# A change to a kernel

A Trainium2 kernel in raw Bass. Each change is traced through the code before it is run; then its result is given, and at the end why.

## The inputs

From the reference program:

~~~python
kernel_name = 'mk_adaln_d2_jaxref_r8_69e230'
~~~

The reference program's inputs, by name, type and shape:

~~~text
L0_attn_x: float32 [1, 2048, 128]
L0_attn_norm_w: float32 [128]
L0_attn_in_proj_w: float32 [512, 128]
L0_attn_conv_w: float32 [256, 1, 4]
L0_attn_conv_b: float32 [256]
L0_attn_x_proj_w: float32 [96, 256]
L0_attn_dt_proj_w: float32 [256, 64]
L0_attn_dt_proj_b: float32 [256]
L0_attn_A_log: float32 [256, 16]
L0_attn_D: float32 [256]
L0_attn_out_proj_w: float32 [128, 256]
L0_ffn_n1_w: float32 [128]
L0_ffn_n2_w: float32 [128]
L0_ffn_wq: float32 [128, 128]
L0_ffn_wk: float32 [128, 128]
L0_ffn_wv: float32 [128, 128]
L0_ffn_wo: float32 [128, 128]
L0_ffn_qn_w: float32 [8]
L0_ffn_kn_w: float32 [8]
L0_ffn_gate_w: float32 [4, 128]
L0_ffn_e0_up: float32 [256, 128]
L0_ffn_e0_down: float32 [128, 256]
L0_ffn_e1_w1: float32 [256, 128]
L0_ffn_e1_w2: float32 [256, 128]
L0_ffn_e1_down: float32 [128, 256]
L0_ffn_e2_l1: float32 [256, 128]
L0_ffn_e2_l2: float32 [256, 256]
L0_ffn_e2_l3: float32 [256, 256]
L0_ffn_e2_l4: float32 [128, 256]
L0_ffn_e3_down: float32 [128, 128]
L0_ffn_e3_up: float32 [256, 128]
L0_ffn_e3_out: float32 [128, 256]
L0_c: float32 [1, 128]
L0_wmod: float32 [128, 768]
L1_attn_encoder_query: float32 [8, 128, 16]
L1_attn_encoder_value: float32 [8, 128, 16]
L1_attn_mn_w1: float32 [128, 64]
L1_attn_mn_b1: float32 [64]
L1_attn_mn_w2: float32 [64, 128]
L1_attn_mn_b2: float32 [128]
L1_attn_base_metric: float32 [8, 16]
L1_attn_decoder: float32 [128, 128]
L1_attn_hebbian_U: float32 [8, 16, 4]
L1_attn_hebbian_V: float32 [8, 4, 16]
L1_ffn_w_gate: float32 [352, 128]
L1_ffn_w_up: float32 [352, 128]
L1_ffn_w_down: float32 [128, 352]
L1_c: float32 [1, 128]
L1_wmod: float32 [128, 768]
~~~

## The kernel

This version passes the check below. Parts that the changes do not touch are left out, as marked.

~~~python
from contextlib import ExitStack
import numpy as np
import concourse.bass as bass
from concourse import mybir
F32 = mybir.dt.float32
BF16 = mybir.dt.bfloat16
I32 = mybir.dt.int32
ALU = mybir.AluOpType
ACT = mybir.ActivationFunctionType
AX = mybir.AxisListType
P = 128
T = 2048
C = 128
NT = T // P
NCH = 4
CH = T // NCH
DI = 256
NST = 16
NCONV = 4
# ... lines 20 to 25 stand in the diff
NG = HEADS // GH
MZ = 32
MC = C - MZ
VW = 32
KSC = 9 * HD
KSTK = KSC + 3
RANGE = 40.0
NH1 = 8
E1 = C // NH1
PAD = 64
TP = PAD + T
BQ = 32
NB = T // BQ
WK = 96
KD = 6 * E1 + 6
NGR = 32
NEG = -1.0e30
ARENA = 30800
FI = 352
FB = 16
FC = (128, 128, 96)
def weight_columns():
    packs = [
        [("c0", 1), ("c1", 1), ("wmod0", 768), ("wmod1", 768), ("ident", P), ("norm_w", 1)],
        [("in_proj", 2 * DI), ("conv_w", 8), ("conv_b", 2), ("x_proj", 2 * XD), ("dt_proj", DI),
         ("dt_b", 2), ("A_log", 2 * NST), ("D", 2), ("out_proj", 2 * C)],
        [("n1", 1), ("n2", 1), ("wqkv", 3 * C), ("wo", MC), ("qn", 1), ("kn", 1), ("gate", 4),
         ("tri", P), ("lower4", 16), ("qkn_rows", 2 * HD)],
        [("e0_up", 256), ("e0_down", 2 * MC), ("e1_w1", 256), ("e1_w2", 256), ("e1_down", 2 * MC),
         ("e2_l1", 256), ("e2_l2", 512), ("e2_l3", 512), ("e2_l4", 2 * MC),
         ("e3_down", 128), ("e3_up", 256), ("e3_out", 2 * MC)],
        [("encq", C), ("encv", C), ("mn_w1", 64), ("mn_b1", 1), ("mn_w2", C), ("mn_b2", 1),
         ("base", 1), ("decoder", C), ("heb_u", C), ("heb_v", C), ("band", 4 * WK),
         ("hsel", NH1), ("hblk", C), ("parity", 2), ("w_gate", 3 * C), ("w_up", 3 * C), ("w_down", FI)],
    ]
    cols, widths = {}, []
    for n, pack in enumerate(packs):
        at = 0
# ... lines 64 to 68 left out
class Chain:
    def __init__(self, engine, semaphore):
        self.engine, self.semaphore, self.count = engine, semaphore, 0
    def __call__(self, instruction):
        self.count += 1
        instruction.then_inc(self.semaphore, 1)
        self.engine.wait_ge(self.semaphore, self.count)
def adaln_layers_kernel(nc, x_dram, pack_dram, out_dram):
    cols, widths = weight_columns()
    ctx = ExitStack()
    with ctx:
# ... lines 80 to 82 left out
        def sem(name):
            if name not in sems:
                sems[name] = ctx.enter_context(nc.semaphore(name))
            return sems[name]
        ps = ctx.enter_context(nc.psum_tensor("ps", [P, 8 * 512], F32))
        def bank(n, width=512, at=0):
            return ps[:, n * 512 + at:n * 512 + at + width]
# ... lines 90 to 106 left out
        ms = sb("ms", [P, NT])
        rms = sb("rms", [P, NT])
        mhalf = sb("mhalf", [P, NT])
        ident = w("ident")
        arena = sb("arena", [P, ARENA])
        class Arena:
            def __init__(self):
                self.at = 0
            def take(self, shape, dt=F32):
                n = int(np.prod(shape))
                words = n if dt != BF16 else (n + 1) // 2
                a = arena[:, self.at:self.at + words]
                self.at += words
                assert self.at <= ARENA, self.at
                if dt != F32:
                    a = a.bitcast(dt)
                if len(shape) == 2:
                    a = a.rearrange("p (a b) -> p a b", a=shape[0])
                elif len(shape) == 3:
                    a = a.rearrange("p (a b c) -> p a b c", a=shape[0], b=shape[1])
                return a
        shift_dram = nc.dram_tensor("shift_dram", (3, HEADS, T), BF16).ap()
        ones_dram = nc.dram_tensor("ones_dram", (3, NH1, TP), BF16).ap()
        block = ctx.enter_context(nc.Block())
        A = Arena()
        xs = A.take([2, T + NCONV - 1])
        u = A.take([2, T])
        gate_s = A.take([2, T])
        delta = A.take([2, T])
        du = A.take([2, T])
        bc_stack = A.take([T], BF16)
        bc_sel = A.take([2 * NST, P], BF16)
        neg_a = A.take([2 * NST])
        state = A.take([NST, 2])
        mark = A.at
        bc_parts = A.take([2, T], BF16)
        bc_rest = A.take([T])
# ... lines 144 to 152 stand in the diff
                v.bn_stats(stat[:, t, :], x[:, t, :]).then_inc(sem("stats"), 1)
            counts["stats"] += 4
            v.wait_ge(sem("stats"), counts["stats"])
            for t in range(4 * c, 4 * c + 4):
                v.bn_aggr(mv[:, t, :], stat[:, t, :]).then_inc(sem("aggr"), 1)
            counts["aggr"] += 4
            v.wait_ge(sem("aggr"), counts["aggr"])
            v.tensor_scalar(var[:, 4 * c:4 * c + 4], mv[:, 4 * c:4 * c + 4, 1], 1e-5, None, ALU.add)\
                .then_inc(sem("var_ready"), 1)
        def layernorm_rows(v, chain, c, out, layer=None, shift=None):
            counts["rstd"] += 1
            v.wait_ge(sem("rstd_ready"), counts["rstd"])
            for t in range(4 * c, 4 * c + 4):
                v.tensor_scalar(out[:, t, :], x[:, t, :], mv[:, t, 0:1], rstd[:, t:t + 1],
                                ALU.subtract, ALU.mult).then_inc(sem("centred" if layer is not None else "rows_ready"), 1)
            if layer is not None:
                counts["centred"] += 4
                v.wait_ge(sem("centred"), counts["centred"])
                o = out[:, 4 * c:4 * c + 4, :]
                chain(v.tensor_tensor(o, o, mod[:, layer, shift + 1, :].unsqueeze(1).to_broadcast([P, 4, C]), ALU.mult))
                i = v.tensor_tensor(o, o, mod[:, layer, shift, :].unsqueeze(1).to_broadcast([P, 4, C]), ALU.add)
                if layer == 0:
                    i.then_inc(sem("h_rows_ready"), 1)
                else:
                    chain(i)
        ROOTS = "abm"
        def squares_scalar(s, tag, c):
            s.wait_ge(sem("h_rows_ready"), NCH * ROOTS.index(tag) + c + 1)
            for t in range(4 * c, 4 * c + 4):
                s.activation(hn[:, t, :], h[:, t, :], ACT.Square, accum_out=ms[:, t:t + 1])\
                    .then_inc(sem("squares_ready"), 1)
        def rms_rows_scalar(s, tag, c):
            n = NCH * ROOTS.index(tag) + c + 1
            s.wait_ge(sem("squares_ready"), 4 * n)
            s.wait_ge(sem("rms_ready"), n)
            for t in range(4 * c, 4 * c + 4):
                s.activation(hn[:, t, :], h[:, t, :], ACT.Copy, scale=rms[:, t:t + 1]).then_inc(sem("rows_ready"), 1)
        counts_pool = {"var": 0}
        def rstd_pool(g, c):
            rows = slice(4 * c, 4 * c + 4)
            counts_pool["var"] += 1
            g.wait_ge(sem("var_ready"), counts_pool["var"])
            g.tensor_tensor(rstd[:, rows], var[:, rows], mhalf[:, rows], ALU.pow).then_inc(sem("rstd_ready"), 1)
        def rms_pool(g, tag, c, eps):
            rows = slice(4 * c, 4 * c + 4)
            n = NCH * ROOTS.index(tag) + c + 1
            g.wait_ge(sem("squares_ready"), 4 * n)
            g.tensor_scalar(ms[:, rows], ms[:, rows], 1.0 / C, eps, ALU.mult, ALU.add).then_inc(sem("ms_ready"), 1)
            g.wait_ge(sem("ms_ready"), n)
            g.tensor_tensor(rms[:, rows], ms[:, rows], mhalf[:, rows], ALU.pow).then_inc(sem("rms_ready"), 1)
        TURNS = "abomde"
        ROWS = {"a": 0, "b": 1, "m": 2, "d": 3, "e": 4}
        def cols_ready(engine, tag, chunks=NCH):
            engine.wait_ge(sem("cols_ready"), NCH * TURNS.index(tag) + chunks)
        def turn_scalar(s, tag, c, scale, bias=None, pad=0, at=None):
            s.wait_ge(sem("turned"), NCH * TURNS.index(tag) + c + 1)
            dst = hT[:, pad + c * CH:pad + (c + 1) * CH]
            b = bank(c if at is None else at)
            if bias is None:
                i = s.activation(dst, b, ACT.Copy, scale=scale)
            else:
                i = s.activation(dst, b, ACT.Identity, scale=scale, bias=bias)
            i.then_inc(sem("cols_ready"), 1)
        def turn_tensor(pe, tag, c, at=None):
            if tag == "o":
                pe.wait_ge(sem("attended"), (NG - 1) * NCH + c + 1)
            else:
                pe.wait_ge(sem("rows_ready"), NT * ROWS[tag] + 4 * (c + 1))
            for j in range(4):
                i = pe.transpose(bank(c if at is None else at, P, j * P), hn[:, 4 * c + j, :], ident)
# ... lines 223 to 228 stand in the diff
        PAIR_OF_ONES = float(np.frombuffer(np.uint32(0x3F803F80).tobytes(), np.float32)[0])
        MOD_BANK = (0, 6)
        MOD_COLS = 400
        def modulation_vector(v, chain, l):
            v.wait_ge(sem("mod_rows_ready"), l + 1)
            if l == 1:
                v.wait_ge(sem("mod_cols_ready"), 1)
            for part in range(2):
                chain(v.tensor_copy(mod[:, l, 3 * part:3 * part + 3, :].rearrange("p a b -> p (a b)"),
                                    bank(MOD_BANK[l] + part, 384)))
            if l == 1:
                chain(v.tensor_copy(modT[:, 0:1], bank(MOD_BANK[1], 1, MOD_COLS)))
                chain(v.tensor_scalar(modT[:, 1:2], bank(MOD_BANK[1], 1, MOD_COLS + 1), 1.0, None, ALU.add))
            v.tensor_scalar(mod[:, l, 1, :], mod[:, l, 1, :], 1.0, None, ALU.add).then_inc(sem("mod_copied"), 1)
            v.wait_ge(sem("mod_copied"), l + 1)
            chain(v.tensor_scalar(mod[:, l, 4, :], mod[:, l, 4, :], 1.0, None, ALU.add))
        def gates_vector(v, chain, l):
            sign, size = silu_b[:, 0, :], silu_b[:, 1, :]
            for n in (2, 5):
                chain(v.tensor_scalar(sign, mod[:, l, n, :], 0.0, 2.0, ALU.is_ge, ALU.mult))
                chain(v.scalar_tensor_tensor(size, mod[:, l, n, :], -1.0, mod[:, l, n, :], ALU.mult, ALU.max))
                chain(v.tensor_scalar(size, size, 0.25, None, ALU.max))
                chain(v.tensor_scalar(sign, sign, -1.0, None, ALU.add))
                chain(v.tensor_tensor(mod[:, l, n, :], sign, size, ALU.mult))
        def mamba_vector(v, chain):
            v.memset(mhalf[:, :], -0.5).then_inc(sem("mhalf_ready"), 1)
            v.memset(delta[:, 0, 0:ZEROS], 0.0).then_inc(sem("constants_made"), 1)
            v.memset(delta[:, 1, 0:ONES], PAIR_OF_ONES).then_inc(sem("constants_made"), 1)
            v.wait_ge(sem("silu_c_ready"), 1)
            for l in range(2):
                v.tensor_copy(silu_b[:, l, :], silu_c[:, l:l + 1].to_broadcast([P, P])).then_inc(sem("silu_b_ready"), 1)
            v.tensor_copy(identb[:, :], ident)
            v.wait_ge(sem("x_loaded"), 16)
            layernorm_stats(v, 0)
            modulation_vector(v, chain, 0)
            layernorm_stats(v, 1)
            for c in range(NCH):
                if c >= 1 and c + 1 < NCH:
# ... lines 267 to 270 left out
            v.memset(xs[:, :, 0:NCONV - 1], 0.0).then_inc(sem("xs_pad"), 1)
            v.wait_ge(sem("xs_pad"), 1)
            v.wait_ge(sem("pack1_loaded"), 16)
            conv = du
            def convolve(c):
                for k in range(NCONV):
                    for hf in range(2):
                        cw = w("conv_w", NCONV * hf + k, NCONV * hf + k + 1)
                        src = xs[:, hf, c * CH + k:(c + 1) * CH + k]
                        dst = conv[:, hf, c * CH:(c + 1) * CH]
                        if k == 0:
                            v.wait_ge(sem(f"xs_ready{hf}"), c + 1)
                            v.tensor_scalar(dst, src, cw, None, ALU.mult).then_inc(sem("conv_steps"), 1)
                        else:
                            v.wait_ge(sem("conv_steps"), 2 * NCONV * c + 2 * (k - 1) + hf + 1)
                            v.scalar_tensor_tensor(dst, src, cw, dst, ALU.mult, ALU.add).then_inc(sem("conv_steps"), 1)
            def split_bc(c):
                low = slice(DTR, XD)
                tok = slice(c * CH, (c + 1) * CH)
                v.wait_ge(sem("xdbl_ready"), c + 1)
                i = v.tensor_copy(bc_parts[low, 0, tok], bank(c % 2)[low, :])
                chain(i)
                chain(v.tensor_tensor(bc_rest[low, tok], bank(c % 2)[low, :], bc_parts[low, 0, tok], ALU.subtract))
                chain(v.tensor_copy(bc_parts[low, 1, tok], bc_rest[low, tok]))
                v.tensor_tensor(bc_stack[low, tok], bc_rest[low, tok], bc_parts[low, 1, tok], ALU.subtract)\
                    .then_inc(sem("bc_parts_ready"), 1)
            def absolute(c):
                tok = slice(c * CH, (c + 1) * CH)
                v.wait_ge(sem("z_ready"), 2 * c + 2)
                v.scalar_tensor_tensor(du[:, :, tok], delta[:, :, tok], -1.0, delta[:, :, tok], ALU.mult,
                                       ALU.max).then_inc(sem("abs_ready"), 1)
            for c in range(NCH - 1):
                convolve(c)
            split_bc(0)
            convolve(NCH - 1)
            for c in range(1, NCH):
                split_bc(c)
                absolute(c - 1)
            absolute(NCH - 1)
            gates_vector(v, chain, 1)
            for c in range(NCH):
                tok = slice(c * CH, (c + 1) * CH)
# ... lines 313 to 341 stand in the diff
                    heads_vector(v, chain, 0)
        def finish_vector(v, chain, c, n):
            tok = slice(c * CH, (c + 1) * CH)
            rows = slice(4 * c, 4 * c + 4)
            if n == GATE_AT:
                v.wait_ge(sem("read_summed"), NST * (c + 1))
                for hf in range(2):
                    chain(v.scalar_tensor_tensor(u[:, hf, tok], u[:, hf, tok], w("D", hf, hf + 1), bank(SUM_BANK + hf),
                                                 ALU.mult, ALU.add))
                    v.tensor_tensor(gate_s[:, hf, tok], u[:, hf, tok], gate_s[:, hf, tok],
                                    ALU.mult).then_inc(sem("gated_ready"), 1)
            if n == X_AT:
                v.wait_ge(sem("mamba_out_ready"), c + 1)
                po = bank(OUT_BANK).rearrange("p (t c) -> p t c", c=C)
                chain(v.tensor_tensor(hn[:, rows, :], po, h[:, rows, :], ALU.add))
                chain(v.tensor_tensor(hn[:, rows, :], hn[:, rows, :],
                                      mod[:, 0, 2, :].unsqueeze(1).to_broadcast([P, 4, C]), ALU.mult))
                chain(v.tensor_tensor(x[:, rows, :], x[:, rows, :], hn[:, rows, :], ALU.add))
                layernorm_stats(v, c)
            if n == NORM_AT:
                layernorm_rows(v, chain, c, h, 0, 3)
        def mamba_scalar(s, chain):
            s.wait_ge(sem("pack0_loaded"), 16)
            s.activation(silu_c[:, :], w("c0", 0, 2), ACT.Silu).then_inc(sem("silu_c_ready"), 1)
            for k in range(3):
                idc = w("ident", 32 * k, 32 * k + 32)[32 * k:32 * k + 32, :]
                s.activation(bc_sel[32 * k:32 * k + 32, :, :], idc.unsqueeze(2).to_broadcast([32, 32, P]), ACT.Copy)\
                    .then_inc(sem("bc_sel_ready"), 1)
            s.wait_ge(sem("pack1_loaded"), 16)
            s.wait_ge(sem("constants_stored"), 32)
            for c in range(NCH + 1):
                if c < NCH:
                    squares_scalar(s, "a", c)
                if c > 0:
                    rms_rows_scalar(s, "a", c - 1)
                    turn_scalar(s, "a", c - 1, w("norm_w"), at=(c - 1) % 2)
                if c > 1:
                    inproj_scalar(s, c - 2)
            inner_scalar(s, 0)
            inproj_scalar(s, NCH - 1)
            for c in range(1, NCH + 2):
                if c < NCH:
                    inner_scalar(s, c)
                if c <= NCH:
                    low_scalar(s, c - 1)
                if c >= 2:
                    z_scalar(s, c - 2)
            s.activation(neg_a[:, :], w("A_log"), ACT.Exp).then_inc(sem("exp_a_ready"), 1)
            s.wait_ge(sem("exp_a_ready"), 1)
            chain(s.mul(neg_a[:, :], neg_a[:, :], -1.0))
            for c in range(NCH):
                tok = slice(c * CH, (c + 1) * CH)
                s.wait_ge(sem("abs_ready"), c + 1)
                s.activation(du[:, :, tok], du[:, :, tok], ACT.Exp, scale=-1.0).then_inc(sem("exp_ready"), 1)
            for c in range(NCH):
                tok = slice(c * CH, (c + 1) * CH)
                s.wait_ge(sem("exp_ready"), c + 1)
                s.activation(du[:, :, tok], du[:, :, tok], ACT.Ln, bias=1.0).then_inc(sem("log_ready"), 1)
            def copy_b(it):
                s.wait_ge(sem("b_ready"), it + 1)
# ... lines 402 to 407 stand in the diff
            copy_b(1)
            for it in range(ITS):
                c, n = it // NST, it % NST
                tok = slice(c * TC, (c + 1) * TC)
                if n == 0:
                    s.wait_ge(sem("delta_ready"), c + 1)
                for hf in range(2):
                    if it >= 1:
                        s.wait_ge(sem("states_ready"), 2 * (it - 1) + hf + 1)
                    s.activation(bank(DECAY_BANK + hf), delta[:, hf, tok], ACT.Exp,
                                 scale=neg_a[:, NST * hf + n:NST * hf + n + 1]).then_inc(sem("decay_ready"), 1)
                if 0 < it <= ITS - NST:
# ... lines 420 to 425 stand in the diff
                if n == SQUARES_AT:
                    heads_scalar(s, 0)
                if n == RMS_AT:
                    heads_scalar(s, 1)
# ... lines 430 to 436 stand in the diff
                squares_scalar(s, "b", c)
            if n == RMS_AT:
                rms_rows_scalar(s, "b", c)
            if n == TURN_AT:
                turn_scalar(s, "b", c, w("n1"), at=OUT_BANK)
        def inner_scalar(s, c):
            tok = slice(c * CH, (c + 1) * CH)
            for hf in range(2):
                s.wait_ge(sem("conv_steps"), 2 * NCONV * c + 2 * (NCONV - 1) + hf + 1)
                s.activation(u[:, hf, tok], du[:, hf, tok], ACT.Silu, bias=w("conv_b", hf, hf + 1))\
                    .then_inc(sem("u_ready"), 1)
        def inproj_bank(c, m):
            return 2 + (4 * c + m) % 6
        def inproj_scalar(s, c):
            if c == 0:
                s.wait_ge(sem("xs_pad"), 1)
            for m in range(4):
                s.wait_ge(sem("inproj_ready"), 4 * c + m + 1)
                if m < 2:
                    at = NCONV - 1 + c * CH
                    s.activation(xs[:, m, at:at + CH], bank(inproj_bank(c, m)), ACT.Copy).then_inc(sem(f"xs_ready{m}"), 1)
                else:
                    s.activation(gate_s[:, m - 2, c * CH:(c + 1) * CH], bank(inproj_bank(c, m)), ACT.Silu)\
                        .then_inc(sem("gate_ready"), 1)
        def low_scalar(s, c):
            tok = slice(c * CH, (c + 1) * CH)
            s.wait_ge(sem("xdbl_ready"), c + 1)
            s.activation(dt_low[0:DTR, tok], bank(c % 2)[0:DTR, :], ACT.Copy).then_inc(sem("dt_low_ready"), 1)
        def z_scalar(s, c):
            tok = slice(c * CH, (c + 1) * CH)
            for hf in range(2):
                s.wait_ge(sem("dt_ready"), 2 * c + hf + 1)
                s.activation(delta[:, hf, tok], bank(2 + hf), ACT.Identity, bias=w("dt_b", hf, hf + 1))\
                    .then_inc(sem("z_ready"), 1)
        def mamba_tensor(pe):
            pe.wait_ge(sem("pack0_loaded"), 16)
            for l in range(2):
                pe.wait_ge(sem("silu_b_ready"), l + 1)
                for part in range(2):
                    i = pe.matmul(bank(MOD_BANK[l] + part, 384), silu_b[:, l, :],
                                  w(f"wmod{l}", 384 * part, 384 * part + 384),
                                  start=True, stop=True)
                i.then_inc(sem("mod_rows_ready"), 1)
            for n in range(2):
# ... lines 481 to 485 left out
            def project(c):
# ... lines 487 to 490 left out
                for hf in range(2):
                    i = pe.matmul(bank(c % 2)[0:XD, :], w("x_proj", XD * hf, XD * hf + XD), u[:, hf, c * CH:(c + 1) * CH],
                                  start=hf == 0, stop=hf == 1)
# ... lines 494 to 507 left out
                              start=True, stop=True).then_inc(sem("inproj_ready"), 1)
            def turn(c):
                if c >= 2:
                    cols_ready(pe, "a", c - 1)
                turn_tensor(pe, "a", c, at=c % 2)
            def step_size(c):
                pe.wait_ge(sem("dt_low_ready"), c + 1)
                for hf in range(2):
                    if c == 0:
                        pe.wait_ge(sem("gate_ready"), 2 * NCH)
                        pe.wait_ge(sem("xs_ready1"), NCH)
                    else:
                        pe.wait_ge(sem("z_ready"), 2 * (c - 1) + hf + 1)
                    pe.matmul(bank(2 + hf), w("dt_proj", P * hf, P * hf + P, rows=DTR),
                              dt_low[0:DTR, c * CH:(c + 1) * CH], start=True, stop=True).then_inc(sem("dt_ready"), 1)
            turn(0)
            turn(1)
            into(0)
            turn(2)
            into(1)
            turn(3)
            into(2)
            cols_ready(pe, "a")
            project(0)
            into(3)
            for c in range(NCH):
                if c + 1 < NCH:
                    project(c + 1)
                step_size(c)
            pe.wait_ge(sem("z_ready"), 2 * NCH)
            pe.wait_ge(sem("bc_parts_ready"), NCH)
            pe.wait_ge(sem("bc_stacked"), 2 * NCH)
            pe.wait_ge(sem("bc_sel_ready"), 3)
            def widen(it, which):
                if it >= ITS:
                    return
                c, n = it // NST, it % NST
# ... lines 545 to 561 stand in the diff
                    finish_tensor(pe, c - 1, n)
            widen(0, 0)
            widen(0, 1)
            widen(1, 0)
# ... lines 566 to 573 stand in the diff
                    pe.wait_ge(sem("pack2_loaded"), 16)
                    for c in range(3):
                        heads_tensor(pe, c)
                finish_tensor(pe, NCH - 1, n)
        def finish_tensor(pe, c, n):
            if n == GATE_AT:
                pe.wait_ge(sem("gated_ready"), 2 * c + 2)
                if c > 0:
                    cols_ready(pe, "b", c)
                for t in range(4 * c, 4 * c + 4):
                    for hf in range(2):
                        i = pe.matmul(bank(OUT_BANK, P, (t % 4) * P), gate_s[:, hf, t * P:(t + 1) * P],
                                      w("out_proj", C * hf, C * hf + C), start=hf == 0, stop=hf == 1)
                i.then_inc(sem("mamba_out_ready"), 1)
            if n == TURN_AT:
                turn_tensor(pe, "b", c, at=OUT_BANK)
        def mamba_pool(g):
            g.wait_ge(sem("mhalf_ready"), 1)
            rstd_pool(g, 0)
            rstd_pool(g, 1)
            for c in range(NCH):
                if c >= 1 and c + 1 < NCH:
                    rstd_pool(g, c + 1)
                rms_pool(g, "a", c, 1e-5)
            for c in range(NCH):
                tok = slice(c * CH, (c + 1) * CH)
                g.wait_ge(sem("bc_parts_ready"), c + 1)
                for k in range(2):
                    g.tensor_copy(bc_stack[32 * k:32 * k + 32, tok], bc_parts[DTR:XD, k, tok])\
                        .then_inc(sem("bc_stacked"), 1)
# ... lines 604 to 623 stand in the diff
            rms_pool(g, "b", NCH - 1, 1.1920929e-07)
        def mamba_sync(sp):
            sp.dma_start(packs[0][:, :], pack_dram[0]).then_inc(sem("pack0_loaded"), 16)
            sp.dma_start(x[:, :, :], x_dram.rearrange("(t p) c -> p t c", p=P)).then_inc(sem("x_loaded"), 16)
            for n in range(1, 5):
                sp.dma_start(packs[n][:, :], pack_dram[n]).then_inc(sem(f"pack{n}_loaded"), 16)
                if n == 1:
                    sp.wait_ge(sem("constants_made"), 2)
                    for dram, half, words in ((shift_dram, 0, ZEROS), (ones_dram, 1, ONES)):
                        sp.dma_start(dram.rearrange("s h t -> (s h t)").rearrange("(p a) -> p a", p=P),
                                     delta[:, half, 0:words].bitcast(BF16)).then_inc(sem("constants_stored"), 16)
        B = Arena()
        trib = sb("trib", [P, P], BF16)
        vp = B.take([NT, HEADS, VW])
        mark = B.at
        q_stack = B.take([2, GH, T], BF16)
        k_stack = B.take([2, GH, T], BF16)
        probs = B.take([4, 2, CH])
        acc_sb = B.take([2, CH])
        rden = B.take([16])
        B.at = mark
        qk = B.take([NT, 2 * C])
        qk_sq = B.take([NT, 2 * C])
        qk_T = B.take([2, T])
        qk_parts = B.take([2, 3, T], BF16)
        qk_ms = B.take([2 * HEADS * NT])
        qk_rs = B.take([2 * HEADS * NT])
        parts_dram = [nc.dram_tensor(n, (3, C, T), BF16).ap() for n in ("q_parts_dram", "k_parts_dram")]
        CQ = 4 * 2 * HEADS
        TURN_BANKS = ((0, 1), (2, 7))
        wide_range = sb("wide_range", [P, 1], I32)
        w_max = sb("w_max", [P, 2])
        row_top = sb("row_top", [P, 2, P])
        top_T = sb("top_T", [P, 2, P])
        top_parts = sb("top_parts", [P, 2, 3, P], BF16)
        units = [(g, qc, kt) for g in range(NG) for qc in range(NCH) for kt in range(4 * qc + 4)]
        def last_unit(g, qc):
            return units.index((g, qc, 4 * qc + 3))
# ... lines 662 to 674 left out
        def unit_heads(v, chain, c):
# ... lines 676 to 678 left out
            v.tensor_tensor(qkh, qkh, qk_rs[:, CQ * c:CQ * (c + 1)].unsqueeze(2).to_broadcast([P, CQ, HD]),
# ... lines 680 to 694 left out
        def heads_scalar(s, c):
            if c < NCH:
                for t in range(4 * c, 4 * c + 4):
                    s.wait_ge(sem("qkv_ready"), t + 1)
                    s.activation(qk[:, t, :], bank(3 + t % 4, 2 * C), ACT.Copy).then_inc(sem("qk_copied"), 1)
# ... lines 700 to 706 left out
            if c >= 2:
                tok = slice((c - 2) * CH, (c - 1) * CH)
                for side in range(2):
                    s.wait_ge(sem("qk_turned"), 2 * (c - 2) + side + 1)
                    b, f = bank(TURN_BANKS[c % 2][side]), w(("qn", "kn")[side])
                    s.activation(qk_parts[:, side, 0, tok], b, ACT.Copy, scale=f)
                    s.activation(qk_T[:, side, tok], b, ACT.Copy, scale=f).then_inc(sem("qk_cols"), 1)
        def heads_tensor(pe, c):
# ... lines 715 to 721 left out
            if c >= 2:
# ... lines 723 to 725 left out
                for side in range(2):
                    for j in range(4):
                        i = pe.transpose(bank(TURN_BANKS[c % 2][side], P, j * P),
                                         qk[:, 4 * (c - 2) + j, side * C:side * C + C], ident)
                    i.then_inc(sem("qk_turned"), 1)
        def attention_vector(v, chain):
# ... lines 732 to 744 left out
            for n in range(NG * NCH):
# ... lines 746 to 754 left out
                v.tensor_tensor(dst, bank(7).rearrange("p (t j d) -> p t j d", t=4, j=GH)[:, :, :, 0:HD],
                                rden[:, :].rearrange("p (t j) -> p t j", j=GH).unsqueeze(3).to_broadcast([P, 4, GH, HD]),
# ... lines 757 to 763 left out
        def clear_pool(g, half):
            rows = slice(half * NT // 2, (half + 1) * NT // 2)
            g.memset(vp[:, rows, :, :].rearrange("p t h c -> p (t h c)"), 0.0).then_inc(sem("vp_cleared"), 1)
            g.wait_ge(sem("vp_cleared"), 2 * half + 1)
            g.memset(vp[:, rows, :, HD:HD + 1], 1.0).then_inc(sem("vp_cleared"), 1)
# ... lines 769 to 793 left out
        def row_tops_tensor(pe):
# ... lines 795 to 810 left out
            for n in range(2):
                i = pe.transpose(bank(0, P, n * P), row_top[:, n, :], ident)
# ... lines 813 to 846 left out
        def attention_tensor(pe):
# ... lines 848 to 874 left out
            def turn(n):
# ... lines 876 to 878 left out
                for j in range(4):
                    i = pe.transpose(bank(7, P, j * P), acc_sb[:, n % 2, j * P:(j + 1) * P], ident)
# ... lines 881 to 912 left out
        def load_ones(queue, g):
            queue.dma_start(k_stack[KSC:KSTK, g, :, :], ones_dram[:, 0:GH, 0:T]).then_inc(sem(f"stack_loaded{g}"), 16)
# ... lines 915 to 957 left out
        def moe_vector(v, chain):
# ... lines 959 to 961 left out
            def per_row(a):
                return a[:, :].unsqueeze(2).to_broadcast([P, NT, 4])
# ... lines 964 to 974 left out
            mine = route[:, :, :].unsqueeze(3).to_broadcast([P, NT, 4, 4])
            other = route[:, :, :].unsqueeze(2).to_broadcast([P, NT, 4, 4])
            chain(v.tensor_tensor(beats[:, :, :, :], other, mine, ALU.is_gt))
            chain(v.tensor_tensor(ties[:, :, :, :], other, mine, ALU.is_equal))
            lower = w("lower4").rearrange("p (a b) -> p a b", a=4).unsqueeze(1).to_broadcast([P, NT, 4, 4])
# ... lines 980 to 987 left out
            for c in range(NCH):
# ... lines 989 to 1012 left out
                gb = mod[:, 0, 5, :].unsqueeze(1).to_broadcast([P, 4, C])
# ... lines 1014 to 1094 left out
        D.at = 0
        q_sq = D.take([TP])
        mq = D.take([2, TP])
        D.at = NH1 * TP
        d_parts = D.take([2, 3, TP], BF16)
        D.at = NH1 * TP + NB * C + TP
# ... lines 1101 to 1122 left out
        def window_vector(v, chain):
# ... lines 1124 to 1128 left out
            v.tensor_copy(hT[:, 0:PAD], hT[:, PAD:PAD + 1].to_broadcast([P, PAD])).then_inc(sem("hT_padded"), 1)
            v.wait_ge(sem("q_cols"), NCH)
            v.tensor_copy(q_T[:, 0:PAD], q_T[:, PAD:PAD + 1].to_broadcast([P, PAD])).then_inc(sem("q_padded"), 1)
            chain(v.tensor_reduce(sig[:, 0:1], q_T[:, PAD:TP], AX.X, ALU.add))
            chain(v.tensor_reduce(sig[:, 1:2], q_T[:, PAD:TP].rearrange("p (t k) -> p t k", k=8)[:, :, 0], AX.X, ALU.add))
            chain(v.tensor_scalar(sig[:, 2:3], sig[:, 0:1], 1.0 / T, None, ALU.mult))
            v.scalar_tensor_tensor(sig[:, 3:4], sig[:, 1:2], 0.5 / (T // 8), sig[:, 2:3], ALU.mult, ALU.add)\
# ... lines 1136 to 1159 left out
            v.tensor_scalar(ctx_T[:, :], ps[:, 0:T], 0.01, None, ALU.max).then_inc(sem("q_norm_held"), 1)
            v.tensor_scalar(heb_T[:, :], ps[:, 0:T], 0.04, 0.1, ALU.is_gt, ALU.mult).then_inc(sem("q_norm_held"), 1)
# ... lines 1162 to 1190 left out
        def window_out(v, chain, b):
# ... lines 1192 to 1202 left out
            if b % 2 == 1 and 0 <= c < NCH:
# ... lines 1204 to 1206 left out
                chain(v.tensor_tensor(d3, bank(6 + c % 2).rearrange("p (t c) -> p t c", c=C),
                                      mod[:, 1, 2, :].unsqueeze(1).to_broadcast([P, 4, C]), ALU.mult))
                chain(v.tensor_tensor(x[:, rows, :], x[:, rows, :], d3, ALU.add))
                layernorm_stats(v, c)
        def window_pool(g):
            for b in range(NBT):
                nb = near[:, b % 2, :, :]
                g.wait_ge(sem("sums_ready"), b + 1)
                g.tensor_tensor(nb, nb, w_inv[:, :].unsqueeze(2).to_broadcast([P, 16, WK]), ALU.mult)\
# ... lines 1216 to 1229 left out
        def window_scalar(s, chain):
# ... lines 1231 to 1242 left out
            s.activation(heb_m[:, :], bank(5, C), ACT.Copy).then_inc(sem("metric_steps"), 1)
# ... lines 1244 to 1247 left out
            s.activation(n_head[0:NH1, :], ps[0:NH1, 0:TP], ACT.Copy).then_inc(sem("norms_copied"), 1)
# ... lines 1249 to 1258 left out
            def copy_near(b):
                for g in range(4):
# ... lines 1261 to 1263 left out
                    s.activation(near[:, b % 2, 4 * g:4 * g + 4, :].rearrange("p a b -> p (a b)"),
                                 bank(g % 2, 4 * WK), ACT.Copy).then_inc(sem("near_copied"), 1)
# ... lines 1266 to 1269 left out
            for c in range(NCH):
                s.wait_ge(sem("heb_made"), c + 1)
                i = s.activation(ctx_T[:, c * CH:(c + 1) * CH], bank(4 + c), ACT.Copy)
            i.then_inc(sem("heb_ready"), 1)
            for b in range(NBT):
# ... lines 1275 to 1279 left out
                for g in range(4):
# ... lines 1281 to 1284 left out
                    s.activation(w_T[0:WK, k % 2, :], bank(2 + k % 2)[0:WK, :], ACT.Copy).then_inc(sem("w_T_ready"), 1)
                if b + 2 < NBT:
                    copy_near(b + 2)
        def window_tensor(pe):
# ... lines 1289 to 1359 left out
            for b in range(NBT):
# ... lines 1361 to 1363 left out
                for g in range(4):
# ... lines 1365 to 1367 left out
                    for i in range(4):
                        m = pe.transpose(bank(2 + k % 2, P, i * P)[0:WK, :], near[:, b % 2, 4 * g + i, :], ident)
# ... lines 1370 to 1415 left out
        def quantise(v, chain, src, dst, t, scratch):
# ... lines 1417 to 1423 left out
            chain(v.tensor_tensor(dst3, src3, r.unsqueeze(2).to_broadcast([P, nb, FB]), ALU.mult))
# ... lines 1425 to 1428 left out
            return v.tensor_tensor(dst3, dst3, s.unsqueeze(2).to_broadcast([P, nb, FB]), ALU.mult)
# ... lines 1430 to 1451 left out
        def add_out(v, chain, c):
            v.wait_ge(sem("down_made"), FQ * (c + 1))
            rows = slice(4 * c, 4 * c + 4)
            chain(v.tensor_tensor(h[:, rows, :], bank(6 + c % 2).rearrange("p (t c) -> p t c", c=C),
                                  mod[:, 1, 5, :].unsqueeze(1).to_broadcast([P, 4, C]), ALU.mult))
            v.tensor_tensor(x[:, rows, :], x[:, rows, :], h[:, rows, :], ALU.add).then_inc(sem("x_final"), 1)
        E_BANK = 4
        def fp4_scalar(s, chain):
            for n in range(3):
                s.wait_ge(sem("w_turned"), n + 1)
                if n < 2:
                    s.activation(wq_T[:, n * FI:(n + 1) * FI], bank(4 + n, FI), ACT.Copy).then_inc(sem("w_T_copied"), 1)
                else:
                    s.activation(wd_T[:, :, :].rearrange("p a b -> p (a b)"), bank(6, 3 * C), ACT.Copy)\
# ... lines 1466 to 1475 left out
        def gate_up_scalar(s, c):
            if c >= 2:
                s.wait_ge(sem("mid_quantised"), c - 1)
            for t in range(FQ * c, FQ * (c + 1)):
                s.wait_ge(sem("gate_up_made"), t + 1)
                s.activation(mid[:, t, :], bank(2 * (t % 2), FI), ACT.Silu)
                s.activation(up[:, c % 2, (t % FQ) * FI:(t % FQ + 1) * FI], bank(2 * (t % 2) + 1, FI), ACT.Copy)\
                    .then_inc(sem("gate_up_copied"), 1)
        def turn_mid(s, c):
            for t in range(FQ * c, FQ * (c + 1)):
# ... lines 1486 to 1488 left out
                s.activation(mid_T[:, t % 2, :], bank(4 + t % 2, 3 * P), ACT.Copy).then_inc(sem("mid_T_ready"), 1)
        def fp4_tensor(pe):
            pe.wait_ge(sem("w_quantised"), 1)
            pe.wait_ge(sem("contexts_used"), 2 * NBT)
            for n in range(3):
                for j, rows in enumerate(FC):
                    if n < 2:
                        at = (3 * n + j) * C
                        i = pe.transpose(bank(4 + n, rows, j * P), w_all[0:rows, at:at + C], ident[0:rows, 0:rows])
                    else:
                        at = 6 * C + j * P
                        i = pe.transpose(bank(6, C, j * C)[0:rows, :], w_all[:, at:at + rows], ident)
# ... lines 1501 to 1504 left out
            def turn_mid_tile(t):
# ... lines 1506 to 1509 left out
                for j, rows in enumerate(FC):
                    i = pe.transpose(bank(4 + t % 2, P, j * P)[0:rows, :], mid[:, t, j * P:j * P + rows], ident)
# ... lines 1512 to 1582 left out
def packed(inputs):
# ... lines 1584 to 1586 left out
        n, at, width = cols[name]
        a = np.asarray(a).reshape(a.shape[0], -1)
        packs[n][:a.shape[0], at:at + a.shape[1]] = a
    def kfirst(w):
        n, k = w.shape
        return np.ascontiguousarray(w.T.reshape(-1, min(k, P), n).transpose(1, 0, 2))
# ... lines 1593 to 1595 left out
    put("c0", g["L0_c"].T)
    put("c1", g["L1_c"].T)
    put("wmod0", g["L0_wmod"])
    put("wmod1", g["L1_wmod"])
    put("ident", np.eye(P, dtype=np.float32))
    put("norm_w", g["L0_attn_norm_w"][:, None])
    put("in_proj", g["L0_attn_in_proj_w"].T)
# ... lines 1603 to 1605 left out
    put("dt_proj", g["L0_attn_dt_proj_w"].T)
# ... lines 1607 to 1612 left out
    put("wqkv", np.concatenate([g["L0_ffn_wq"].T, g["L0_ffn_wk"].T, g["L0_ffn_wv"].T], 1))
    put("wo", g["L0_ffn_wo"].T[:, MZ:])
# ... lines 1615 to 1617 left out
    put("gate", g["L0_ffn_gate_w"].T)
# ... lines 1619 to 1637 left out
    for h in range(NH1):
        hu[h * rank:(h + 1) * rank, h * E1:(h + 1) * E1] = g["L1_attn_hebbian_U"][h].T
# ... lines 1640 to 1653 left out
def kernel(**inputs):
# ... lines 1655 to 1657 left out
    arrays = {"in_x_dram": np.ascontiguousarray(np.asarray(inputs["L0_attn_x"]).reshape(T, C))}
# ... lines 1659 to 1662 left out
    out = nc.dram_tensor("out_0_dram", (T, C), F32, kind="ExternalOutput").ap()
    adaln_layers_kernel(nc, aps[0], aps[1:], out)
    r = _run(nc, [arrays], core_ids=[0])
    return np.asarray(r.results[0]["out_0_dram"]).reshape(1, T, C)
~~~

## The check

Each version is built for the chip and then run in the instruction-level simulator with its race detector on. The run must end, and the outputs must be finite and agree with the reference within bounds. A version can fail by a data race, a semaphore race, a deadlock, NaN or inf, wrong values, a read of memory that it has not written, or a refusal by the build. The simulator fills memory that was never written with NaN and refuses most reads of bytes that still belong to an earlier tile. The race detector takes semaphore waits and drains, with what follows from them, as order. Queue order serves between TensorE's matmuls and transposes, except in the row-tile case below; on another engine it does not order a compute instruction's write after an earlier compute instruction's read, whatever the distance. It also counts as data races, when nothing orders them, two engines on one PSUM bank and 32-partition quadrant, reads included; two matmuls from different row tiles of one tiling mode into one bank and quadrant; and two Pool instructions in which different Q7 cores both read or both write the same 16 partitions, the cores being counted from each operand's start partition. A wait on an engine's compute instruction covers its earlier compute instructions. Most reads of SBUF or PSUM bytes last written under another tensor's name are refused, padding included.

## Change 1, to the kernel above

~~~diff
--- before.py
+++ after.py
@@ -20,6 +20,9 @@
 DTR = 64
 XD = DTR + 2 * NST
 TC = CH
+RING = 3
+HELD = 4
+SHARE = 3
 HEADS = 16
 HD = C // HEADS
 GH = 4
@@ -144,9 +147,11 @@
         dt_low = A.take([T])
         A.at = mark
         b_wide = A.take([2, TC])
-        inflow = A.take([2, 2 * TC])
-        states = A.take([2, 2, TC])
-        read = A.take([2, 2 * TC])
+        inflow = A.take([RING, 2 * TC])
+        c_wide = A.take([2, TC])
+        A.at = 0
+        states = A.take([HELD, 2, TC])
+        assert A.at <= 2 * (T + NCONV - 1)
         counts = {"stats": 0, "aggr": 0, "centred": 0, "rstd": 0}
         def layernorm_stats(v, c):
             for t in range(4 * c, 4 * c + 4):
@@ -223,6 +228,13 @@
             i.then_inc(sem("turned"), 1)
         ITS = NCH * NST
         B_BANK, C_BANK, DECAY_BANK, SUM_BANK, OUT_BANK = 0, 1, 3, 5, 7
+        def by_pool(it):
+            return it % SHARE == SHARE - 1
+        def read_done(engine, it):
+            if by_pool(it):
+                engine.wait_ge(sem("read_by_pool"), (it + 1) // SHARE)
+            else:
+                engine.wait_ge(sem("read_by_vector"), it + 1 - (it + 1) // SHARE)
         GATE_AT, X_AT, NORM_AT, SQUARES_AT, RMS_AT, TURN_AT = 0, 2, 5, 6, 8, 10
         ZEROS = 3 * HEADS * T // P // 2
         ONES = 3 * NH1 * TP // P // 2
@@ -313,29 +325,32 @@
                 v.wait_ge(sem("log_ready"), c + 1)
                 chain(v.scalar_tensor_tensor(delta[:, :, tok], delta[:, :, tok], 0.0, du[:, :, tok], ALU.max, ALU.add))
                 v.tensor_tensor(du[:, :, tok], delta[:, :, tok], u[:, :, tok], ALU.mult).then_inc(sem("delta_ready"), 1)
+            def read_vector(it):
+                if by_pool(it):
+                    return
+                v.wait_ge(sem("c_ready"), it + 1)
+                v.wait_ge(sem("state_kept"), min(it + 1, ITS - NST))
+                o = states[:, it % HELD, :, :]
+                v.tensor_tensor(o, o, bank(C_BANK + it % 2).unsqueeze(1).to_broadcast([P, 2, TC]),
+                                ALU.mult).then_inc(sem("read_by_vector"), 1)
             for it in range(ITS):
                 c, n = it // NST, it % NST
                 v.wait_ge(sem("inflow_ready"), it + 1)
-                if it >= 2:
-                    v.wait_ge(sem("read_ready"), it - 1)
-                    v.wait_ge(sem("state_kept"), min(it - 1, ITS - NST))
+                if it >= HELD:
+                    v.wait_ge(sem("read_summed"), it - HELD + 1)
                 for hf in range(2):
                     v.wait_ge(sem("decay_ready"), 2 * it + hf + 1)
                     if c > 0 and hf == 0:
                         v.wait_ge(sem("state_kept"), NST * (c - 1) + n + 1)
                     first = 0.0 if c == 0 else state[:, n, hf:hf + 1]
-                    v.tensor_tensor_scan(states[:, it % 2, hf, :], bank(DECAY_BANK + hf),
-                                         inflow[:, it % 2, hf * TC:(hf + 1) * TC], first,
+                    v.tensor_tensor_scan(states[:, it % HELD, hf, :], bank(DECAY_BANK + hf),
+                                         inflow[:, it % RING, hf * TC:(hf + 1) * TC], first,
                                          ALU.mult, ALU.add).then_inc(sem("states_ready"), 1)
-                v.wait_ge(sem("states_ready"), 2 * it + 2)
-                v.wait_ge(sem("c_ready"), it + 1)
-                if it >= 2:
-                    v.wait_ge(sem("read_summed"), it - 1)
-                v.tensor_tensor(read[:, it % 2, :].rearrange("p (a t) -> p a t", a=2), states[:, it % 2, :, :],
-                                bank(C_BANK + it % 2).unsqueeze(1).to_broadcast([P, 2, TC]),
-                                ALU.mult).then_inc(sem("read_ready"), 1)
+                if it > 0:
+                    read_vector(it - 1)
                 if c > 0:
                     finish_vector(v, chain, c - 1, n)
+            read_vector(ITS - 1)
             for n in range(NST):
                 finish_vector(v, chain, NCH - 1, n)
                 if n == X_AT:
@@ -402,6 +417,12 @@
                 if it >= 2:
                     s.wait_ge(sem("inflow_ready"), it - 1)
                 s.activation(b_wide[:, it % 2, :], bank(B_BANK), ACT.Copy).then_inc(sem("b_wide_ready"), 1)
+            def copy_c(it):
+                k = it // SHARE
+                s.wait_ge(sem("c_ready"), it + 1)
+                if k >= 2:
+                    s.wait_ge(sem("read_by_pool"), k - 1)
+                s.activation(c_wide[:, k % 2, :], bank(C_BANK + it % 2), ACT.Copy).then_inc(sem("c_wide_ready"), 1)
             s.wait_ge(sem("pack2_loaded"), 16)
             s.wait_ge(sem("delta_ready"), 1)
             copy_b(0)
@@ -420,6 +441,8 @@
                     keep_state(s, it - 1)
                 if it + 2 < ITS:
                     copy_b(it + 2)
+                if by_pool(it):
+                    copy_c(it)
                 if c > 0:
                     finish_scalar(s, c - 1, n)
             for n in range(NST):
@@ -430,7 +453,7 @@
                 finish_scalar(s, NCH - 1, n)
         def keep_state(s, it):
             s.wait_ge(sem("states_ready"), 2 * it + 2)
-            s.activation(state[:, it % NST, :], states[:, it % 2, :, TC - 1], ACT.Copy)\
+            s.activation(state[:, it % NST, :], states[:, it % HELD, :, TC - 1], ACT.Copy)\
                 .then_inc(sem("state_kept"), 1)
         def finish_scalar(s, c, n):
             if n == SQUARES_AT:
@@ -545,17 +568,20 @@
                 if which == 0 and it >= 1:
                     pe.wait_ge(sem("b_wide_ready"), it)
                 if which == 1 and it >= 2:
-                    pe.wait_ge(sem("read_ready"), it - 1)
+                    if by_pool(it - 2):
+                        pe.wait_ge(sem("c_wide_ready"), (it - 1) // SHARE)
+                    else:
+                        read_done(pe, it - 2)
                 dst = bank(B_BANK) if which == 0 else bank(C_BANK + it % 2)
                 pe.matmul(dst, bc_sel[0:3 * 2 * NST, NST * which + n, :], bc_stack[0:3 * 2 * NST, c * TC:(c + 1) * TC],
                           start=True, stop=True).then_inc(sem(("b_ready", "c_ready")[which]), 1)
             def accumulate(it):
                 c, n = it // NST, it % NST
-                pe.wait_ge(sem("read_ready"), it + 1)
+                read_done(pe, it)
                 if n == 0 and c > 0:
                     pe.wait_ge(sem("gated_ready"), 2 * c)
                 for hf in range(2):
-                    i = pe.matmul(bank(SUM_BANK + hf), ident, read[:, it % 2, hf * TC:(hf + 1) * TC],
+                    i = pe.matmul(bank(SUM_BANK + hf), ident, states[:, it % HELD, hf, :],
                                   start=n == 0, stop=n == NST - 1)
                 i.then_inc(sem("read_summed"), 1)
                 if c > 0:
@@ -566,8 +592,9 @@
             for it in range(ITS):
                 widen(it + 1, 1)
                 widen(it + 2, 0)
-                if it > 0:
-                    accumulate(it - 1)
+                if it > 1:
+                    accumulate(it - 2)
+            accumulate(ITS - 2)
             accumulate(ITS - 1)
             for n in range(NST):
                 if n == TURN_AT:
@@ -604,20 +631,33 @@
                     g.wait_ge(sem("bc_stacked"), 2 * c + k + 1)
             g.wait_ge(sem("conv_steps"), 2 * NCONV * NCH)
             clear_pool(g, 0)
+            def read_pool(it):
+                if not by_pool(it):
+                    return
+                g.wait_ge(sem("states_ready"), 2 * it + 2)
+                g.wait_ge(sem("state_kept"), min(it + 1, ITS - NST))
+                g.wait_ge(sem("c_wide_ready"), (it + 1) // SHARE)
+                o = states[:, it % HELD, :, :]
+                g.tensor_tensor(o, o, c_wide[:, it // SHARE % 2, :].unsqueeze(1).to_broadcast([P, 2, TC]), ALU.mult)\
+                    .then_inc(sem("read_by_pool"), 1)
             for it in range(ITS):
                 c, n = it // NST, it % NST
                 if n == 0:
                     g.wait_ge(sem("delta_ready"), c + 1)
                 g.wait_ge(sem("b_wide_ready"), it + 1)
-                if it >= 2:
-                    g.wait_ge(sem("states_ready"), 2 * (it - 1))
-                g.tensor_tensor(inflow[:, it % 2, :].rearrange("p (a t) -> p a t", a=2), du[:, :, c * TC:(c + 1) * TC],
+                if it >= RING:
+                    g.wait_ge(sem("states_ready"), 2 * (it - RING + 1))
+                g.tensor_tensor(inflow[:, it % RING, :].rearrange("p (a t) -> p a t", a=2), du[:, :, c * TC:(c + 1) * TC],
                                 b_wide[:, it % 2, :].unsqueeze(1).to_broadcast([P, 2, TC]), ALU.mult)\
                     .then_inc(sem("inflow_ready"), 1)
+                if it >= 2:
+                    read_pool(it - 2)
                 if c > 0 and n == X_AT + 2:
                     rstd_pool(g, c - 1)
                 if c > 0 and n == NORM_AT + 2:
                     rms_pool(g, "b", c - 1, 1.1920929e-07)
+            for it in range(ITS - 2, ITS):
+                read_pool(it)
             g.wait_ge(sem("gated_ready"), 2 * NCH)
             clear_pool(g, 1)
             rstd_pool(g, NCH - 1)
~~~

### Trace

1. Hunks in order.
   - Constants: RING = 3, HELD = 4, SHARE = 3.
   - Arena: `inflow` gets 3 slots, `c_wide` is new, `read` goes, and `states` moves to arena word 0 with 4 slots.
   - Helpers: `by_pool` and `read_done`, on semaphores `read_by_pool` and `read_by_vector`.
   - Vector: the product with C becomes `read_vector`, in place in `states` and one trip late. The waits on `read_ready` and `states_ready` go, and a `read_summed` wait guards the slot.
   - ScalarE: `copy_c` copies C_BANK + it % 2 to `c_wide`; `keep_state` indexes by HELD.
   - TensorE: `widen` waits on `c_wide_ready` or `read_done`; `accumulate` reads `states` and runs two trips late instead of one.
   - Pool: `read_pool` is added two trips late, and the inflow guard uses RING.

2. Space and slots. `states` takes 4·2·512 = 4096 words, and `xs` is 2·2051 = 4102 words, so the assert holds. After `mark`, `b_wide` + `inflow` + `c_wide` take 1024 + 3072 + 1024 = 5120 words. The old `b_wide`, `inflow`, `states` and `read` took 1024 + 2048 + 2048 + 2048 = 7168, so less of the arena is taken after `mark`.

3. Is `xs` dead when `states` is first written? Its last readers are the convolutions. Pool does `g.wait_ge(sem("conv_steps"), 2 * NCONV * NCH)` before its first inflow, and the scan does `v.wait_ge(sem("inflow_ready"), it + 1)`. That chain closes it.

4. Does anything else live at word 0? `vp = B.take([NT, HEADS, VW])` is B's first take: 16·16·32 = 8192 words from 0. `clear_pool(g, 0)` clears rows 0 to 7, which are words 0 to 4095, and sets the ones column at HD = 8. It runs before the Pool loop. The new `states` then covers exactly words 0 to 4095 and overwrites those zeros and ones. The order is clean, because inflow follows the memsets on Pool and the scan waits for inflow. The only other printed clear is half 1, so attention's ones column would be garbage in rows 0 to 7. That is a wrong-values fault if the run gets that far.

5. `inflow` ring. At it = 3 Pool waits `states_ready` ≥ 2, so scan 0 has consumed slot 0. At it = 63 it waits 122, which is scan 60. Closed.

6. `states` slots. At it = 4 the vector waits `read_summed` ≥ 1, so `accumulate(0)` has read slot 0. That implies the product was done, by `read_done(pe, it)`. Closed as to data order; whether the wait can always be met is step 9.

7. `c_wide` and counts. Pool trips are 2, 5, 8, ..., 62. `copy_c(8)` has k = 2 and waits `read_by_pool` ≥ 1, that is trip 2, which used slot 0. `read_pool(2)` waits `c_wide_ready` ≥ 1. For vector trips the count is it + 1 − (it + 1) // 3: trip 0 gives 1, trip 1 gives 2, trip 3 gives 3. The counts agree. Pool's operands are all SBUF; the copy out of PSUM is on ScalarE, as the Trainium skill's PSUM page requires, since GpSimd cannot access PSUM.

8. Does `read_vector(it)` wait for its own scan? Up to it = 47, `state_kept` ≥ it + 1 follows `states_ready` 2·it + 2. From 48 to 62 the wait is stuck at 48, but the next scan pair first waits `decay_ready` for it + 1, and that ScalarE exp waited `states_ready` of trip it. For the final `read_vector(ITS - 1)`, 63 % 3 = 0, so Vector does it. Its waits are `c_ready` ≥ 64 and `state_kept` ≥ 48; neither covers scan 63. `finish_vector(2, 15)` has no branch for n = 15. The removed `v.wait_ge(sem("states_ready"), 2 * it + 2)` covered this. The skill's VectorE page says the DRAIN does not make a same-engine read-after-write safe, so trip 63 holds a data race, if it is reached.

9. Can every engine get past the chunk boundary? Take Vector trip it = 16 (c = 1, n = 0). It scans 16, runs `read_vector(15)`, then calls `finish_vector(v, chain, 0, 0)`. GATE_AT is 0, so it waits `read_summed` ≥ NST·1 = 16, which needs `accumulate(15)`. `read_vector(16)` comes only in Vector trip 17, after this wait.

10. Where does TensorE issue `accumulate(15)`? `accumulate(it - 2)` places it in PE trip 17, after `widen(18, 1)` and `widen(19, 0)`. PE trip 16 issued `accumulate(14)`, so `read_summed` stands at 15 at most.

11. What does `widen(18, 1)` wait for? It tests `by_pool(16)`: 16 % 3 = 1, not 2, so it runs `read_done(pe, 16)`, which is `read_by_vector` ≥ 17 − 17 // 3 = 12. Vector products among trips 0 to 15 are 16 minus the Pool trips 2, 5, 8, 11, 14, giving 11. The twelfth is `read_vector(16)`. So PE waits for `read_vector(16)` before `accumulate(15)`, while Vector waits for `accumulate(15)` before `read_vector(16)`. No other printed line issues either instruction.

12. Was this cycle in the passing code? There `accumulate(15)` was in PE trip 16, after `widen(17, 1)`, which needed `read_ready` ≥ 16, the product of trip 15. Vector issued that product in trip 15, ahead of its gate wait in trip 16. The two extra delays, one on each engine, close the loop.

13. Do earlier trips run? For it below 16 there is no `finish_vector`. PE trip 5, for example, needs the product of trip 4, made in Vector trip 5, whose scan needs `read_summed` ≥ 2, that is `accumulate(1)` in PE trip 3. These advance. So trip 16 is where the run stops, on every schedule.

14. Ranking. The wait cycle between Vector and TensorE at trip 16 is certain and comes first. The unwaited scan at trip 63 and the overwritten `vp` constants at attention both lie beyond it. The forecast is a hang.

Verdict before the run: it deadlocks (chance of passing: 2 in 100).

### Result

The version deadlocked.

~~~text
DeadlockException: Deadlock detected!
simulate(): machine quiescent with 25 timeline(s) still parked — deadlock:
  core 0 I-11776: parked on SemWait { wait: SyncWait { sync_type: semaphore, id: 216, ant_name: Some("b_wide_ready"), wait_mode: sem_ge_imm, wait_value: Some(20), wait_reg: None }, receive_overhead_ns: 8 }
  core 0 I-12064: parked on SemWait { wait: SyncWait { sync_type: semaphore, id: 147, ant_name: Some("qk_parts_ready"), wait_mode: sem_ge_imm, wait_value: Some(1), wait_reg: None }, receive_overhead_ns: 0 }
  core 0 I-4537: parked on SemWait { wait: SyncWait { sync_type: semaphore, id: 215, ant_name: Some("b_ready"), wait_mode: sem_ge_imm, wait_value: Some(20), wait_reg: None }, receive_overhead_ns: 4 }
  core 0 I-460: parked on SemWait { wait: SyncWait { sync_type: semaphore, id: 133, ant_name: Some("read_summed"), wait_mode: sem_ge_imm, wait_value: Some(16), wait_reg: None }, receive_overhead_ns: 7 }
  core 0 I-6833: parked on SemWait { wait: SyncWait { sync_type: semaphore, id: 132, ant_name: Some("read_by_vector"), wait_mode: sem_ge_imm, wait_value: Some(12), wait_reg: None }, receive_overhead_ns: 29 }
[cut]
~~~

## Trying a fix

Step 11 names it: `read_summed` ≥ 16 is Vector's gate, `read_by_vector` ≥ 12 is TensorE's `widen(18, 1)`; `b_ready` and `b_wide_ready` ≥ 20 follow. `accumulate` must precede `widen`. ScalarE's turn at trip 26 closes another cycle through `state_kept`. Steps 8 and 4 give the remaining repairs.

~~~diff
--- before.py
+++ after.py
@@ -329,4 +329,5 @@
                 if by_pool(it):
                     return
+                v.wait_ge(sem("states_ready"), 2 * it + 2)
                 v.wait_ge(sem("c_ready"), it + 1)
                 v.wait_ge(sem("state_kept"), min(it + 1, ITS - NST))
@@ -461,5 +462,5 @@
             if n == RMS_AT:
                 rms_rows_scalar(s, "b", c)
-            if n == TURN_AT:
+            if n == TURN_AT + 2:
                 turn_scalar(s, "b", c, w("n1"), at=OUT_BANK)
         def inner_scalar(s, c):
@@ -591,8 +592,8 @@
             widen(1, 0)
             for it in range(ITS):
+                if it > 1:
+                    accumulate(it - 2)
                 widen(it + 1, 1)
                 widen(it + 2, 0)
-                if it > 1:
-                    accumulate(it - 2)
             accumulate(ITS - 2)
             accumulate(ITS - 1)
@@ -631,5 +632,4 @@
                     g.wait_ge(sem("bc_stacked"), 2 * c + k + 1)
             g.wait_ge(sem("conv_steps"), 2 * NCONV * NCH)
-            clear_pool(g, 0)
             def read_pool(it):
                 if not by_pool(it):
@@ -660,4 +660,5 @@
                 read_pool(it)
             g.wait_ge(sem("gated_ready"), 2 * NCH)
+            clear_pool(g, 0)
             clear_pool(g, 1)
             rstd_pool(g, NCH - 1)
~~~

TensorE now sums trip 15 before waiting for product 16. At trip 26 ScalarE waited for a turn behind product 26, which needs `state_kept` 27 from trip 27; turning at n = 12 lets trips 27 and 28 begin. Product 63 waits for its scan. Both clears follow `gated_ready` 8, hence `read_summed` 64, so `vp` keeps its ones. The main risk is a left-out reader of `vp` that relies on the early clear; it likely waits on `vp_cleared`. Chance of passing: 80 in 100.

The patched version passed the check.

The run confirms that the patched version ends with values in bounds; it was not run on a chip. The patch cures the fault and keeps the rings, the Pool share and the in-place product. It gives up the half 0 clear ahead of the scans and the widening ahead of each sum. By recount `TURN_AT + 1` would also serve. That `accumulate` must precede `widen` is too strict: taking back either of the two delays of step 12 would also open this gate. No run tested a hunk alone, and that `vp` readers wait on `vp_cleared` is a guess at left-out lines.

## Why change 1 failed

The deciding rule comes from the code: each engine passes its waits in program order, so a count cannot be met when its last increment stands behind a wait that needs the waiting engine's own later work. Before the change, TensorE summed trip 15 behind no product later than that of trip 15, which Vector had already issued.

By recount the same rule applies at the turn. The old product went to `read` and needed no kept state, and its sum ran one trip later, so the turn could be made while ScalarE waited for it. The in-place product must wait until the state has been kept.

A chip would hang too, since the Trainium skill's page on debugging hangs names unsatisfiable semaphore waits as a cause.

The trace in hindsight. Steps 9 to 11 decided it. Step 12 also holds on recount: either delay alone leaves no cycle at this gate.

The trace did not look past the gate to ScalarE's wait for `turned`, where the code holds a second cycle. No run reached it unpatched, since the stop at trip 16 comes first.

The failing run settles only the hang. The unwaited scan of trip 63 in step 8 and attention's use of the `vp` constants in step 4 were not reached; the overwrite of those constants itself begins in trip 0. The patched version has neither: `read_vector` gains `v.wait_ge(sem("states_ready"), 2 * it + 2)`, and `clear_pool(g, 0)` moves behind the Pool loop. Step 4's effect in attention rested on left-out lines.

To carry over. When a change to a software pipeline delays a step or gives it a new wait, write out the issue order at the chunk boundary and at every later stage that hangs on the delayed step. Check that no engine waits for a count whose last increment sits behind a wait for work that the first engine issues only later, directly or through other engines.
